# A change to a kernel

A Trainium2 kernel in Tile for eight cores. Each change is traced through the code before it is run; then its result is given, and at the end why.

## The inputs

From the reference program:

~~~python
kernel_name = 'mk_seq_postln_d2_jaxref_r8_a54be9'
~~~

The reference program's inputs, by name, type and shape, before any split over the cores:

~~~text
L0_attn_x: bfloat16 [2, 512, 512]
L0_attn_wq: bfloat16 [512, 4096]
L0_attn_wk: bfloat16 [512, 1024]
L0_attn_wv: bfloat16 [512, 1024]
L0_attn_wo: bfloat16 [4096, 512]
L0_ffn_W_gate: bfloat16 [1376, 512]
L0_ffn_W_up: bfloat16 [1376, 512]
L0_ffn_W_down: bfloat16 [512, 1376]
L1_attn_Wq: bfloat16 [512, 512]
L1_attn_Wk: bfloat16 [512, 128]
L1_attn_Wv: bfloat16 [512, 128]
L1_attn_Wo: bfloat16 [512, 512]
L1_ffn_weight: bfloat16 [512, 512]
L1_ffn_lora_A: bfloat16 [8, 512, 16]
L1_ffn_lora_B: bfloat16 [8, 16, 512]
L1_ffn_gw1: bfloat16 [32, 512]
L1_ffn_gb1: bfloat16 [32]
L1_ffn_ln_gamma: bfloat16 [32]
L1_ffn_ln_beta: bfloat16 [32]
L1_ffn_gw2: bfloat16 [8, 32]
L1_ffn_gb2: bfloat16 [8]
~~~

## The kernel

This version passes the check below.

~~~python
import math
import ml_dtypes
import numpy as np
import concourse.bass as bass
from concourse import mybir
from concourse.kernels.custom_comms.mesh import (
    tile_mesh_allgather_device,
    tile_mesh_alltoall_device,
)
A = mybir.AluOpType
AF = mybir.ActivationFunctionType
AX = mybir.AxisListType
BF = mybir.dt.bfloat16
F32 = mybir.dt.float32
F16 = mybir.dt.float16
RG = [list(range(8))]
ALL8 = ("core_a", "core_b", "hbm")
NEG = -1.0e30
EPS = 1e-5
def input_shard_spec():
    return {
        "L0_attn_wq": (None, ALL8),
        "L0_attn_wk": (None, ALL8),
        "L0_attn_wv": (None, ALL8),
        "L0_ffn_W_gate": ("core_a", ("core_b", "hbm")),
        "L0_ffn_W_up": ("core_a", ("core_b", "hbm")),
        "L0_ffn_W_down": (("core_b", "hbm"), "core_a"),
        "L1_ffn_weight": (ALL8, None),
    }
def _bits(a, half):
    a = a.astype(np.float32)
    return a.astype(np.float16).view(ml_dtypes.bfloat16) if half else a.astype(ml_dtypes.bfloat16)
def _consts():
    parts, off, n = [], {}, 0
    def add(name, a, half=True):
        nonlocal n
        off[name] = (n, n + a.shape[1], half)
        parts.append(_bits(a, half))
        n += a.shape[1]
    p = np.arange(128)
    add("ident", np.eye(128), False)
    add("ident16", np.eye(128))
    r0 = np.zeros((128, 128))
    for d in range(64):
        r0[d + 64, d] = -1.0
        r0[d, d + 64] = 1.0
    add("rot0", r0)
    r1 = np.zeros((128, 128))
    for j in range(4):
        for d in range(8):
            r1[32 * j + d + 8, 32 * j + d] = -1.0
            r1[32 * j + d, 32 * j + d + 8] = 1.0
    add("rot1", r1)
    q, k = p[:, None], p[None, :]
    prev = np.where(k > q, 0.0, NEG)
    own = np.where(k <= q, 0.0, NEG)
    add("mask", np.concatenate([prev, own], 1), False)
    pos = np.arange(512)[None, :]
    inv = 10000.0 ** (-(np.arange(128) % 64) / 64.0)
    add("cos0", np.cos(pos * inv[:, None]))
    add("sin0", np.sin(pos * inv[:, None]))
    kneg = np.zeros((128, 128))
    kneg[0, 16::32] = -1.0
    add("kneg", kneg)
    pick = np.zeros((128, 128))
    for j in range(4):
        pick[32 * j:32 * j + 16] = np.tile(np.repeat(np.eye(16), 4, 1), (1, 2))
    add("pick", pick, False)
    add("experts", np.tile(np.repeat(np.arange(8), 16)[None, :], (128, 1)))
    return np.concatenate(parts, 1), off
def _rank_consts():
    out, off = [], {}
    for r in range(8):
        parts, n = [], 0
        def add(name, a, half=True):
            nonlocal n
            off[name] = (n, n + a.shape[1], half)
            parts.append(_bits(a, half))
            n += a.shape[1]
        pos = np.tile(8 * np.arange(64) + r, 2)
        inv = 1.0 / 500000.0 ** (np.arange(0, 16, 2) / 16.0)
        cos = np.zeros((128, 128))
        sin = np.zeros((128, 128))
        for j in range(4):
            for d in range(16):
                cos[32 * j + d] = np.cos(pos * inv[d % 8])
                sin[32 * j + d] = np.sin(pos * inv[d % 8])
            cos[32 * j + 16] = 1.0
        add("cos1", np.repeat(cos, 4, 1))
        add("sin1", np.repeat(sin, 4, 1))
        add("cosk", cos)
        add("sink", sin)
        kk = (8 * np.arange(16)[None, :] + np.arange(8)[:, None]).reshape(-1)
        qq = 8 * np.arange(16) + r
        mask = np.zeros((128, 128))
        for j in range(4):
            mask[32 * j:32 * j + 16] = np.where(kk[None, :] <= qq[:, None], 0.0, NEG)
        add("mask", mask, False)
        out.append(np.concatenate(parts, 1))
    return np.stack(out), off
def kernel(tc, ins, outs):
    nc = tc.nc
    V, S, G, T = nc.vector, nc.scalar, nc.gpsimd, nc.tensor
    out = outs[0]
    cdata, co = _consts()
    rdata, ro = _rank_consts()
    cdram = nc.inline_tensor(cdata, name="kconst")
    rdram = nc.inline_tensor(rdata, name="krank")
    pool_cm = tc.sbuf_pool(name="main", bufs=1)
    work_cm = tc.sbuf_pool(name="work", bufs=2)
    with pool_cm as pool, work_cm as work:
        l0_cm = tc.sbuf_pool(name="l0", bufs=1)
        l0 = l0_cm.__enter__()
        ones = pool.tile([128, 128], BF, name="ones")
        ones4 = pool.tile([128, 512], BF, name="ones4")
        ones16 = pool.tile([1, 128], F16, name="ones16")
        G.memset(ones16[:], 1.0)
        V.memset(ones[:], 1.0)
        V.memset(ones4[:], 1.0)
        pid = nc.sync.partition_id()
        x_sb = l0.tile([128, 8, 512], BF, name="x_sb")
        xv = ins["L0_attn_x"][:, :, :].rearrange("b (n p) d -> p (b n) d", p=128)
        consts = pool.tile([128, cdata.shape[1]], BF, name="consts")
        nid = co["ident16"][1]
        wk = l0.tile([128, 4, 128], BF, name="wk")
        wv = l0.tile([128, 4, 128], BF, name="wv")
        wq = l0.tile([128, 4, 512], BF, name="wq")
        nc.scalar.dma_start(out=consts[:, 0:nid], in_=cdram[:, 0:nid])
        nc.sync.dma_start(out=x_sb[:, 0:2], in_=xv[:, 0:2])
        nc.sync.dma_start(out=x_sb[:, 2:4], in_=xv[:, 2:4])
        nc.sync.dma_start(out=x_sb[:, 4:6], in_=xv[:, 4:6])
        nc.scalar.dma_start(out=wk[:], in_=ins["L0_attn_wk"][:, :].rearrange("(c p) n -> p c n", p=128))
        nc.scalar.dma_start(out=wq[:], in_=ins["L0_attn_wq"][:, :].rearrange("(c p) n -> p c n", p=128))
        nc.sync.dma_start(out=consts[:, nid:], in_=cdram[:, nid:])
        nc.sync.dma_start(out=x_sb[:, 6:8], in_=xv[:, 6:8])
        nc.sync.dma_start(out=wv[:], in_=ins["L0_attn_wv"][:, :].rearrange("(c p) n -> p c n", p=128))
        def C(name):
            a, b, half = co[name]
            return consts[:, a:b].bitcast(F16) if half else consts[:, a:b]
        ident = C("ident")
        ident16 = C("ident16")
        wg = l0.tile([128, 2, 6, 128], BF, name="wg")
        wd = l0.tile([128, 6, 128], BF, name="wd")
        w1 = l0.tile([64, 512], BF, name="w1")
        G.memset(wd[:, 5], 0.0)
        for m, nm in enumerate(("L0_ffn_W_gate", "L0_ffn_W_up")):
            src = ins[nm]
            nc.sync.dma_start(out=wg[:, m, 0:5], in_=src[0:640, :].rearrange("(k p) d -> p k d", p=128))
            nc.sync.dma_start(out=wg[0:48, m, 5], in_=src[640:688, :])
        nc.sync.dma_start(out=wd[:, 0:5], in_=ins["L0_ffn_W_down"][:, 0:640].rearrange("p (k f) -> p k f", k=5))
        nc.sync.dma_start(out=wd[:, 5, 80:128], in_=ins["L0_ffn_W_down"][:, 640:688])
        nc.sync.dma_start(out=w1[:], in_=ins["L1_ffn_weight"][:, :])
        x_own = pool.tile([128, 512], BF, name="x_own")
        nc.sync.dma_start(
            out=x_own[:],
            in_=ins["L0_attn_x"][:, :, :].rearrange("b (i r) d -> r (b i) d", r=8)[bass.ds(pid, 1)].rearrange("r p d -> (r p) d"),
        )
        wo = pool.tile([128, 32, 512], BF, name="wo")
        wov = ins["L0_attn_wo"][:, :].rearrange("(r h p) n -> p h r n", h=4, p=128)
        wo_rh = wo[:].rearrange("p (r h) n -> p h r n", h=4)
        for h in range(4):
            nc.sync.dma_start(out=wo_rh[:, h], in_=wov[:, h])
        rconst = pool.tile([128, rdata.shape[2]], BF, name="rconst")
        wq1r = pool.tile([128, 4, 512], BF, name="wq1r")
        wk1r = pool.tile([128, 4, 128], BF, name="wk1r")
        wv1 = pool.tile([128, 4, 128], BF, name="wv1")
        wo1 = pool.tile([128, 4, 512], BF, name="wo1")
        lA = pool.tile([128, 4, 8, 16], BF, name="lA")
        lB = pool.tile([128, 512], BF, name="lB")
        gw1 = pool.tile([32, 512], BF, name="gw1")
        gw2 = pool.tile([8, 32], BF, name="gw2")
        gvec = pool.tile([32, 2], BF, name="gvec")
        gvecf = pool.tile([32, 2], F32, name="gvecf")
        brow = pool.tile([1, 40], BF, name="brow")
        def RC(name):
            a, b, half = ro[name]
            return rconst[:, a:b].bitcast(F16) if half else rconst[:, a:b]
        def late_loads(after):
            first = nc.sync.dma_start(out=wq1r[:], in_=ins["L1_attn_Wq"][:, :].rearrange("(c p) n -> p c n", p=128))
            tc.add_manual_dep(
                first.ins, after.ins.name,
                mybir.DependencyInfo(mybir.DependencyClass.Sync, mybir.DependencyReason.DATA))
            with tc.issue_after(first.ins):
                nc.sync.dma_start(out=wk1r[:], in_=ins["L1_attn_Wk"][:, :].rearrange("(c p) n -> p c n", p=128))
                nc.sync.dma_start(out=wv1[:], in_=ins["L1_attn_Wv"][:, :].rearrange("(c p) n -> p c n", p=128))
                nc.sync.dma_start(out=rconst[:], in_=rdram[bass.ds(pid, 1), :, :].rearrange("r p n -> (r p) n"))
                wo1v = ins["L1_attn_Wo"][:, :].rearrange("(g j h d) n -> j h d g n", j=2, h=4, d=16)
                for j in range(2):
                    for h in range(4):
                        nc.sync.dma_start(out=wo1[32 * h + 16 * j:32 * h + 16 * j + 16], in_=wo1v[j, h])
                for c in range(4):
                    nc.sync.dma_start(out=lA[:, c], in_=ins["L1_ffn_lora_A"][:, 128 * c:128 * c + 128, :].rearrange("e p r -> p e r"))
                nc.sync.dma_start(out=lB[:], in_=ins["L1_ffn_lora_B"][:, :, :].rearrange("e r n -> (e r) n"))
                nc.sync.dma_start(out=gw1[:], in_=ins["L1_ffn_gw1"][:, :])
                nc.sync.dma_start(out=gw2[:], in_=ins["L1_ffn_gw2"][:, :])
                nc.sync.dma_start(out=gvec[:, 0:1], in_=ins["L1_ffn_ln_gamma"][:].unsqueeze(1))
                nc.sync.dma_start(out=gvec[:, 1:2], in_=ins["L1_ffn_ln_beta"][:].unsqueeze(1))
                nc.sync.dma_start(out=brow[:, 0:32], in_=ins["L1_ffn_gb1"][:].unsqueeze(0))
                nc.sync.dma_start(out=brow[:, 32:40], in_=ins["L1_ffn_gb2"][:].unsqueeze(0))
        mhalf = pool.tile([128, 1], F32, name="mhalf")
        G.memset(mhalf[:], -0.5)
        mhalf2 = pool.tile([128, 1], F32, name="mhalf2")
        wq1 = pool.tile([128, 4, 2, 4, 4, 32], BF, name="wq1")
        wk1 = pool.tile([128, 4, 2, 4, 32], BF, name="wk1")
        G.memset(wq1[:].rearrange("p a b c d e -> p (a b c d e)"), 0.0)
        G.memset(wk1[:].rearrange("p a b c d -> p (a b c d)"), 0.0)
        mpad = pool.tile([128, 2, 4, 128], F16, name="mpad")
        G.memset(mpad[:].rearrange("p a b c -> p (a b c)"), 0.0)
        ksend = pool.tile([128, 2, 128], F16, name="ksend")
        vsend = pool.tile([128, 8, 17], F16, name="vsend")
        G.memset(vsend[:, :, 16], 1.0)
        def mm(o, l, r, start, stop, **kw):
            return T.matmul(o, l, r, start=start, stop=stop, **kw)
        def keep_warm(dst, k, after):
            with tc.issue_after(after.ins):
                for _ in range(k):
                    mm(dst, ones[:], ones4[:], True, True, skip_group_check=True)
        def halves(t):
            return [t[:, 0:256], t[:, 256:512]]
        def layernorm(ys, outs, split=False):
            st = work.tile([128, 2, 6], F32, tag="ln_st2")
            mv = work.tile([128, 2], F32, tag="ln_mv")
            ve = work.tile([128, 1], F32, tag="ln_ve")
            rs = work.tile([128, 1], F32, tag="ln_rs")
            for hf in range(2):
                V.bn_stats(st[:, hf], ys[hf])
            V.bn_aggr(mv[:], st[:])
            V.tensor_scalar(ve[:], mv[:, 1:2], EPS, None, A.add)
            last = G.tensor_tensor(rs[:], ve[:], mhalf[:], A.pow)
            if split:
                nb = work.tile([128, 1], F32, tag="ln_nb")
                V.scalar_tensor_tensor(nb[:], mv[:, 0:1], -1.0, rs[:], A.mult, A.mult)
                S.activation(outs[0], ys[0], AF.Identity, bias=nb[:], scale=rs[:])
            else:
                V.tensor_scalar(outs[0], ys[0], mv[:, 0:1], rs[:], A.subtract, A.mult)
            V.tensor_scalar(outs[1], ys[1], mv[:, 0:1], rs[:], A.subtract, A.mult)
            return last
        def transpose_x(xn, banks, xT):
            for hf in range(2):
                ps = banks[hf].rearrange("p (c t) -> p c t", c=2)
                for c in range(2):
                    T.transpose(ps[:, c], xn[hf][:, 128 * c:128 * c + 128], ident16)
                (S.copy, V.tensor_copy)[hf](xT[:, 2 * hf:2 * hf + 2], ps)
        def mm2(ys, l, r, start, stop):
            for hf in range(2):
                last = mm(ys[hf], l, r[:, 256 * hf:256 * hf + 256], start, stop)
            return last
        def emit_out(xn):
            ov = out[:, :, :].rearrange("b (i r) d -> (b i) r d", r=8)
            for hf in range(2):
                cols = slice(256 * hf, 256 * hf + 256)
                res = l1.tile([128, 8, 256], BF, name=f"res{hf}")
                tile_mesh_allgather_device(
                    tc, res[:], xn[hf], "R p f -> S p R f", replica_groups=RG, stream=f"out{hf}")
                (nc.sync, nc.scalar)[hf].dma_start(out=ov[:, :, cols], in_=res[:])
        xT = l0.tile([128, 4, 1024], BF, name="xT")
        qT = l0.tile([128, 4, 1024], F16, name="qT")
        kT = l0.tile([128, 1024], F16, name="kT")
        Vs = l0.tile([128, 8, 128], F16, name="Vs")
        wsend = l0.tile([128, 2400], BF, name="wsend")
        wallA = pool.tile([128, 8, 1376], BF, name="wallA")
        wallB = pool.tile([128, 8, 1024], BF, name="wallB")
        gu = wallA[:].rearrange("p r (m f) -> p r m f", m=2)
        dT = wallB[:, :, 0:768].rearrange("p r (k f) -> p r k f", k=6)
        wT = wallB[:, :, 768:1024].rearrange("p r (k f) -> p r k f", k=4)
        gw1T = pool.tile([128, 4, 32], BF, name="gw1T")
        gw2T = pool.tile([32, 8], BF, name="gw2T")
        asend = [l0.tile([128, 8, 128], F16, name=f"asend{p}") for p in range(3)]
        last_send = [l0.tile([128, 8, 64], F16, name=f"last_send{p}") for p in range(2)]
        arecv = [l0.tile([128, 8, 128], F16, name=f"arecv{p}") for p in range(4)]
        sc0 = 1.0 / math.sqrt(128.0)
        with tc.psum_pool(name="ps0", bufs=1) as pp:
            def tp_tile():
                return pp.tile([128, 512], BF, name="tp", tag="tp", bufs=2)[:]
            def mm_tile():
                return pp.tile([128, 512], F32, name="mm", tag="mm", bufs=2)
            def s_tile():
                return pp.tile([128, 512], F32, name="s", tag="s", bufs=2)
            def warm(k):
                for _ in range(k):
                    mm(wps[:], ones[:], ones4[:], True, True)
            wps = pp.tile([128, 512], F32, name="o", tag="o", bufs=2)
            def x_block(n):
                ps = tp_tile()
                for c in range(4):
                    T.transpose(ps[:, 128 * c:128 * c + 128], x_sb[:, n, 128 * c:128 * c + 128], ident)
                src = ps.rearrange("p (c t) -> p c t", c=4)
                dst = xT[:, :, 128 * n:128 * n + 128]
                if n % 2 == 0:
                    V.tensor_copy(dst, src)
                else:
                    S.copy(dst, src)
            def project(ps, w, hf):
                for c in range(4):
                    mm(ps, w(c), xT[:, c, 512 * hf:512 * hf + 512], c == 0, c == 3)
            def rope(ps, dst, hf, scale, add_engine):
                qs = work.tile([128, 512], F16, tag="qs")
                t1 = work.tile([128, 512], F16, tag="t1")
                t2 = work.tile([128, 512], F16, tag="t2")
                S.activation(qs[:], ps, AF.Copy, scale=scale)
                V.tensor_tensor(t1[:], qs[:], C("cos0"), A.mult)
                def rest():
                    rot = mm_tile()
                    mm(rot[:], C("rot0"), qs[:], True, True)
                    V.tensor_tensor(t2[:], rot[:], C("sin0"), A.mult)
                    add_engine.tensor_tensor(dst, t1[:], t2[:], A.add)
                return rest
            def k_piece(hf):
                ps = s_tile()
                project(ps[:], lambda c: wk[:, c], hf)
                return rope(ps[:], kT[:, 512 * hf:512 * hf + 512], hf, 1.0, V)
            def q_piece(h, hf, first=False):
                ps = s_tile() if first else mm_tile()
                project(ps[:], lambda c: wq[:, c, 128 * h:128 * h + 128], hf)
                return rope(ps[:], qT[:, h, 512 * hf:512 * hf + 512], hf, sc0, V if first else G)
            def v_piece(g):
                ps = s_tile()
                for n in range(4):
                    for c in range(4):
                        b = 4 * g + n
                        mm(ps[:, 128 * n:128 * n + 128], xT[:, c, 128 * b:128 * b + 128], wv[:, c], c == 0, c == 3)
                S.copy(Vs[:, 4 * g:4 * g + 4].rearrange("p a b -> p (a b)"), ps[:])
            def w_piece(i):
                ps = tp_tile()
                copy = S.copy if i % 2 else V.tensor_copy
                if i < 2:
                    for k in range(4):
                        T.transpose(ps[:, 128 * k:128 * k + 128], wg[:, i, k], ident)
                    copy(wsend[:, 688 * i:688 * i + 512], ps)
                elif i == 2:
                    for m in range(2):
                        T.transpose(ps[:, 256 * m:256 * m + 128], wg[:, m, 4], ident)
                        T.transpose(ps[:, 256 * m + 128:256 * m + 176], wg[0:48, m, 5], ident[0:48, 0:48])
                    copy(
                        wsend[:, 0:1376].rearrange("p (m f) -> p m f", m=2)[:, :, 512:688],
                        ps.rearrange("p (m f) -> p m f", m=2)[:, :, 0:176])
                elif i == 3:
                    for k in range(4):
                        T.transpose(ps[:, 128 * k:128 * k + 128], wd[:, k], ident)
                    copy(wsend[:, 1376:1888], ps)
                else:
                    for k in range(4, 6):
                        T.transpose(ps[:, 128 * k - 512:128 * k - 384], wd[:, k], ident)
                    for c in range(4):
                        T.transpose(ps[:, 256 + 64 * c:320 + 64 * c], w1[:, 128 * c:128 * c + 128], ident[0:64, 0:64])
                    return copy(wsend[:, 1888:2400], ps)
            units = [(h, m) for h in range(4) for m in range(4)]
            state = {}
            def block_lo(m, i):
                return 128 if m % 2 == 0 and i == 0 else 0
            def scores(u):
                h, m = units[u]
                s = s_tile()
                sv = s[:].rearrange("p (a b) -> p a b", a=2)
                negm = work.tile([128, 2], F32, tag="negm", bufs=4)
                sums = work.tile([128, 2], F32, tag="sums", bufs=4)
                rec = work.tile([128, 2], F32, tag="rec", bufs=4)
                for i in range(2):
                    n, lo = 2 * m + i, block_lo(m, i)
                    mm(sv[:, i, lo:256], qT[:, h, 128 * n:128 * n + 128], kT[:, 128 * n - 128 + lo:128 * n + 128], True, True)
                ms = work.tile([128, 2, 256], F32, tag="ms", bufs=3)
                P = work.tile([128, 2, 256], F16, tag="P", bufs=3)
                Pn = work.tile([128, 2, 256], F16, tag="Pn", bufs=4)
                for i in range(2):
                    lo = block_lo(m, i)
                    V.tensor_tensor_reduce(
                        ms[:, i, lo:256], sv[:, i, lo:256], C("mask")[:, lo:256], -1.0, 3.0e38, A.add, A.min, negm[:, i:i + 1])
                for i in range(2):
                    lo = block_lo(m, i)
                    S.activation(P[:, i, lo:256], ms[:, i, lo:256], AF.Exp, bias=negm[:, i:i + 1], scale=-1.0, accum_out=sums[:, i:i + 1])
                V.reciprocal(rec[:], sums[:])
                for i in range(2):
                    lo = block_lo(m, i)
                    if u >= 13 and i == 1:
                        V.tensor_scalar(Pn[:, i, lo:256], P[:, i, lo:256], rec[:, i:i + 1], None, A.mult)
                    else:
                        G.tensor_scalar(Pn[:, i, lo:256], P[:, i, lo:256], rec[:, i:i + 1], 1.0, A.mult, A.mult)
                state[u] = Pn
            def probs_T(u):
                h, m = units[u]
                Pn = state[u]
                pt = tp_tile()
                pt = pt.bitcast(F16)
                o = block_lo(m, 0)
                PT = work.tile([128, 512], F16, tag="PT", bufs=3)
                for i in range(2):
                    for k in range(block_lo(m, i) // 128, 2):
                        c = 256 * i + 128 * k
                        T.transpose(pt[:, c:c + 128], Pn[:, i, 128 * k:128 * k + 128], ident16)
                V.tensor_copy(PT[:, o:], pt[:, o:])
                state[u] = PT
            def context(u):
                h, m = units[u]
                PT = state.pop(u)
                o = pp.tile([128, 512], F32, name="o", tag="o", bufs=2)[:, 0:256]
                for i in range(2):
                    lo = block_lo(m, i) // 128
                    for k in range(lo, 2):
                        c = 256 * i + 128 * k
                        mm(o[:, 128 * i:128 * i + 128], Vs[:, 2 * m + i - 1 + k], PT[:, c:c + 128], k == lo, k == 1)
                dst, at = (asend[h], 32 * m) if h < 3 else (last_send[m // 2], 32 * (m % 2))
                state["mark"] = S.copy(
                    dst[:].rearrange("p r f -> p f r")[:, at:at + 32, :], o.rearrange("p (i r) -> p i r", r=8))
            def out_proj(a, b, hfs=(0, 1)):
                for hf in hfs:
                    for k in range(a, b):
                        h, r = divmod(k, 8)
                        last = mm(
                            yps[hf], arecv[h][:, r, :],
                            wo[:, 4 * r + h, 256 * hf:256 * hf + 256], False, k == 31)
                return last
            warm(7)
            for n in range(4):
                x_block(n)
                warm(1)
            rest = [k_piece(0), q_piece(0, 0, True)]
            rest.pop(0)()
            for n in range(4, 6):
                x_block(n)
            rest.pop(0)()
            v_piece(0)
            for n in range(6, 8):
                x_block(n)
            kr = k_piece(1)
            fill = {
                0: lambda: (kr(), v_piece(1), w_piece(0)),
                1: lambda: (w_piece(1), w_piece(2)),
                7: lambda: w_piece(3),
                9: lambda: w_piece(4),
            }
            pieces = {0: (0, 1), 1: (1, 0), 3: (1, 1), 5: (2, 0), 7: (2, 1), 8: (3, 0), 10: (3, 1)}
            pend = None
            before = {16: (9, 12), 17: (12, 14), 18: (14, 16), 19: (16, 18)}
            after = {12: (0, 2), 13: (2, 5), 14: (5, 7), 15: (7, 9)}
            def iteration(t):
                nonlocal pend
                if t < 16:
                    scores(t)
                if pend:
                    pend()
                    pend = None
                if t in pieces:
                    pend = q_piece(*pieces[t])
                if t in fill:
                    fill[t]()
                if t == 2:
                    tile_mesh_allgather_device(
                        tc, wallA[:], wsend[:, 0:1376], "R p f -> S p R f", replica_groups=RG, stream="weights")
                if t == 9:
                    tile_mesh_allgather_device(
                        tc, wallB[:], wsend[:, 1376:2400], "R p f -> S p R f", replica_groups=RG, stream="weights2")
                if t in before:
                    out_proj(*before[t])
                if 3 <= t < 19:
                    probs_T(t - 3)
                if t >= 4:
                    context(t - 4)
                if t in after:
                    out_proj(*after[t])
                if t in (17, 19):
                    hf = (t - 17) // 2
                    tile_mesh_alltoall_device(
                        tc, arecv[3][:, :, 64 * hf:64 * hf + 64], last_send[hf][:], replica_groups=RG, stream=f"last{hf}")
                elif t >= 7 and t % 4 == 3:
                    g = (t - 7) // 4
                    tile_mesh_alltoall_device(tc, arecv[g][:], asend[g][:], replica_groups=RG, stream=f"heads{g}")
            for t in range(12):
                iteration(t)
            yps = [mm_tile()[:, 0:256] for _ in range(2)]
            mm2(yps, ident, x_own[:], True, False)
            with tc.manual_schedule(engines={mybir.EngineType.PE}):
                for t in range(12, 20):
                    iteration(t)
            late_loads(state["mark"])
            out_proj(18, 24)
            keep_warm(s_tile()[:], 8, out_proj(24, 32))
            x1 = pool.tile([128, 512], F16, name="x1")
            ln1 = layernorm(yps, halves(x1), split=True)
            x1T = pool.tile([128, 4, 128], F16, name="x1T")
            transpose_x(halves(x1), [tp_tile().bitcast(F16)[:, 0:256] for _ in range(2)], x1T)
        l0_cm.__exit__(None, None, None)
        l1_cm = tc.sbuf_pool(name="l1", bufs=1, reuse_waits="tile")
        l1 = l1_cm.__enter__()
        with tc.psum_pool(name="ps1", bufs=1, reuse_waits="tile") as pp:
            yps = [pp.tile([128, 256], F32, name=f"y{hf}", tag=f"y{hf}")[:] for hf in range(2)]
            mm2(yps, ident, x1[:], True, False)
            hT = l1.tile([128, 12, 128], F16, name="hT")
            for g in range(3):
                pg = pp.tile([128, 4, 128], F32, tag="g", bufs=2)
                pu = pp.tile([128, 4, 128], F32, tag="u", bufs=2)
                for m, ps in enumerate((pg, pu)):
                    for q in range(4):
                        fh, k = divmod(4 * g + q, 6)
                        lo = 128 * k if k < 5 else 560
                        for c in range(4):
                            mm(ps[:, q], gu[:, 4 * fh + c, m, lo:lo + 128], x1T[:, c], c == 0, c == 3)
                sg = work.tile([128, 512], F16, tag="sg")
                S.activation(sg[:], pg[:].rearrange("p a b -> p (a b)"), AF.Silu)
                V.tensor_tensor(hT[:, 4 * g:4 * g + 4].rearrange("p a b -> p (a b)"), pu[:].rearrange("p a b -> p (a b)"), sg[:], A.mult)
                for hf in range(2):
                    for q in range(4):
                        fh, k = divmod(4 * g + q, 6)
                        last = mm(
                            yps[hf], hT[:, 4 * g + q], dT[:, 4 * fh + 2 * hf:4 * fh + 2 * hf + 2, k, :], False, g == 2 and q == 3)
            wps = pp.tile([128, 4, 128], F32, tag="u", bufs=2)
            keep_warm(wps[:].rearrange("p a b -> p (a b)"), 8, last)
            x2 = l1.tile([128, 512], F16, name="x2")
            layernorm(yps, halves(x2), split=True)
            x2T = l1.tile([128, 4, 128], F16, name="x2T")
            gps = pp.tile([128, 512], BF, tag="gw")
            for c in range(4):
                T.transpose(gps[:, 32 * c:32 * c + 32], gw1[:, 128 * c:128 * c + 128], ident[0:32, 0:32])
            T.transpose(gps[0:32, 128:136], gw2[:], ident[0:8, 0:8])
            V.tensor_copy(gw1T[:].rearrange("p a b -> p (a b)"), gps[:, 0:128])
            V.tensor_copy(gw2T[:], gps[0:32, 128:136])
            banks = [
                pp.tile([128, 1024], F16, name="tpa", tag="tp")[:, 0:256],
                pp.tile([128, 4, 128], F32, name="tpb", tag="g", bufs=2)[:].rearrange("p a b -> p (a b)").bitcast(F16)[:, 0:256],
            ]
            transpose_x(halves(x2), banks, x2T)
        with tc.issue_after(ln1.ins):
            for c in range(4):
                for kvh in range(2):
                    G.tensor_copy(
                        wq1[:, c, kvh, :, :, 0:16],
                        wq1r[:, c].rearrange("p (v j h d) -> p v h j d", v=2, j=4, h=4)[:, kvh],
                    )
                G.tensor_copy(wk1[:, c, :, :, 0:16], wk1r[:, c].rearrange("p (v j d) -> p v j d", v=2, j=4))
            PT1 = l1.tile([128, 8, 2, 256], F16, name="PT1")
            PT23 = l1.tile([128, 8, 2, 256], F16, name="PT23")
            for t in (PT1, PT23):
                G.memset(t[:, :, :, 0:64].rearrange("p a b c -> p (a b) c"), 0.0)
            G.tensor_copy(gvecf[:], gvec[:])
        kall = [l1.tile([128, 8, 128], F16, name=f"kall{kvh}") for kvh in range(2)]
        vall = l1.tile([128, 8, 136], F16, name="vall")
        kP = l1.tile([128, 2, 8, 128], F16, name="kP")
        q1T = l1.tile([128, 2, 512], F16, name="q1T")
        qaT = l1.tile([128, 2, 512], F16, name="qaT")
        with tc.psum_pool(name="ps2", bufs=1, reuse_waits="tile") as pp:
            def k_half(kvh):
                kps = pp.tile([128, 128], F32, tag=f"k{kvh}")
                mm(kps[:], C("kneg")[0:1, :], ones16[0:1, :], True, False)
                for c in range(4):
                    mm(kps[:], wk1[:, c, kvh].rearrange("p a b -> p (a b)"), x2T[:, c], False, c == 3)
                ks = work.tile([128, 128], F16, tag="ks")
                S.copy(ks[:], kps[:])
                kr = pp.tile([128, 128], F32, tag="kr")
                mm(kr[:], C("rot1"), ks[:], True, True)
                t1 = work.tile([128, 128], F16, tag="kt1")
                t2 = work.tile([128, 128], F16, tag="kt2")
                V.tensor_tensor(t1[:], ks[:], RC("cosk"), A.mult)
                V.tensor_tensor(t2[:], kr[:], RC("sink"), A.mult)
                V.tensor_tensor(ksend[:, kvh], t1[:], t2[:], A.add)
                tile_mesh_allgather_device(
                    tc, kall[kvh][:], ksend[:, kvh], "R p f -> S p R f", replica_groups=RG, stream=f"keys{kvh}")
            def values():
                vps = pp.tile([128, 128], F32, tag="v")
                for c in range(4):
                    mm(vps[:], x2T[:, c], wv1[:, c], c == 0, c == 3)
                V.tensor_copy(vsend[:, :, 0:16], vps[:].rearrange("p (k d) -> p k d", k=8))
                tile_mesh_allgather_device(
                    tc, vall[:], vsend[:].rearrange("p k d -> p (k d)"), "R (q i) f -> S (R i) q f",
                    sizes={"q": 8, "i": 16}, replica_groups=RG, stream="values")
            def q_half(kvh):
                qps = pp.tile([128, 512], F32, tag="q", bufs=2)
                qv = qps[:].rearrange("p (t h) -> p h t", h=4)
                for h in range(4):
                    for c in range(4):
                        mm(qv[:, h], wq1[:, c, kvh, h].rearrange("p a b -> p (a b)"), x2T[:, c], c == 0, c == 3)
                qs = work.tile([128, 512], F16, tag="qs")
                S.activation(qs[:], qps[:], AF.Copy, scale=0.25)
                rot = pp.tile([128, 512], F32, tag="rot", bufs=2)
                mm(rot[:], C("rot1"), qs[:], True, True)
                t1 = work.tile([128, 512], F16, tag="t1")
                t2 = work.tile([128, 512], F16, tag="t2")
                if kvh == 0:
                    V.tensor_tensor(t1[:], qs[:], RC("cos1"), A.mult)
                    V.tensor_tensor(t2[:], rot[:], RC("sin1"), A.mult)
                    V.tensor_tensor(q1T[:, kvh], t1[:], t2[:], A.add)
                else:
                    rs = work.tile([128, 512], F16, tag="rots")
                    S.copy(rs[:], rot[:])
                    G.tensor_tensor(t1[:], qs[:], RC("cos1"), A.mult)
                    G.tensor_tensor(t2[:], rs[:], RC("sin1"), A.mult)
                    G.tensor_tensor(q1T[:, kvh], t1[:], t2[:], A.add)
            k_half(0)
            q_half(0)
            k_half(1)
            values()
            for kvh in range(2):
                (V.tensor_copy, S.copy)[kvh](
                    kP[:, kvh].rearrange("p q (r i) -> p q r i", r=8),
                    kall[kvh][:].rearrange("p r (q i) -> p q r i", q=8),
                )
            q_half(1)
        PT0 = l1.tile([128, 8, 512], F16, name="PT0")
        ctxn = l1.tile([128, 4, 8, 16], F16, name="ctxn")
        ctxT = l1.tile([128, 4, 128], F16, name="ctxT")
        with tc.psum_pool(name="ps3", bufs=1, reuse_waits="tile") as pp:
            def a_tile():
                return pp.tile([128, 2, 512], F32, name="A", tag="A", bufs=2)
            def b_tile():
                return pp.tile([128, 2, 512], F32, name="B", tag="B", bufs=2)
            def max_tile(kvh, gs, jp):
                a = a_tile()
                segs, o = [], 0
                for g in gs:
                    segs.append((g, o))
                    o += 128 * (g + 1)
                for x, (g, o) in enumerate(segs):
                    for b in range(2):
                        for jj in range(2):
                            rows = slice(64 * jp + 32 * jj, 64 * jp + 32 * jj + 32)
                            mm(a[64 * b:64 * b + 64, jj, o + 128 * g:o + 128 * g + 128], C("pick")[rows, 0:64], RC("mask")[rows],
                               x == 0, True, tile_position=(64 * jp + 32 * jj, 64 * b), skip_group_check=True)
                for (g, o) in segs:
                    for b in range(2):
                        for jj in range(2):
                            j = 2 * jp + jj
                            mm(a[64 * b:64 * b + 64, jj, o:o + 128 * (g + 1)],
                               q1T[32 * j:32 * j + 32, kvh, 256 * b + 64 * g:256 * b + 64 * g + 64],
                               kP[32 * j:32 * j + 32, kvh, 4 * b:4 * b + g + 1, :],
                               False, True, tile_position=(32 * j, 64 * b), skip_group_check=True)
                for (g, o) in segs:
                    dst = mpad[:, kvh, g].rearrange("p (j d) -> p j d", j=4)[:, 2 * jp:2 * jp + 2, 16:17]
                    V.tensor_reduce(dst, a[:, :, o:o + 128 * (g + 1)], AX.X, A.max)
            def max_T(kvh, jp):
                mt = a_tile()
                mtb = mt[:, 0].bitcast(F16)[:, 0:512].rearrange("p (b g c) -> p b g c", b=2, g=4)
                rows = slice(64 * jp, 64 * jp + 64)
                for g in range(4):
                    T.transpose(mtb[rows, :, g], mpad[:, kvh, g, rows], ident16, tile_position=(0, 64 * jp))
                V.tensor_tensor(qaT[rows, kvh], q1T[rows, kvh], mt[rows, 0].bitcast(F16)[:, 0:512], A.add)
            def sc2(o, kvh, j, b, kb):
                mm(o, kP[32 * j:32 * j + 32, kvh, 4 * b + kb, :],
                   qaT[32 * j:32 * j + 32, kvh, 256 * b + 64 * kb:256 * b + 256],
                   False, True, tile_position=(32 * j, 0), skip_group_check=True)
            def mask2(o, j, start):
                rows = slice(32 * j, 32 * j + 32)
                mm(o, RC("mask")[rows], C("pick")[rows], start, True, tile_position=(32 * j, 0), skip_group_check=True)
            def exp_tile(kvh, jp, i, ring=b_tile):
                t = ring()
                at = slice(4 * kvh + 2 * jp, 4 * kvh + 2 * jp + 2)
                for jj in range(2):
                    j = 2 * jp + jj
                    if i == 0:
                        mask2(t[:, jj].rearrange("p (b c) -> p b c", b=2)[:, :, 0:64], j, True)
                    elif i == 1:
                        mask2(t[:, jj, 0:384].rearrange("p (b c) -> p b c", b=2)[:, :, 0:64], j, True)
                    else:
                        for b in range(2):
                            mask2(t[:, jj, 192 * b:192 * b + 128], j, b == 0)
                for b in range(2):
                    for jj in range(2):
                        j = 2 * jp + jj
                        if i == 0:
                            sc2(t[:, jj, 256 * b:256 * b + 256], kvh, j, b, 0)
                        elif i == 1:
                            sc2(t[:, jj, 192 * b:192 * b + 192], kvh, j, b, 1)
                        else:
                            sc2(t[:, jj, 192 * b:192 * b + 64], kvh, j, b, 3)
                            sc2(t[:, jj, 192 * b + 64:192 * b + 192], kvh, j, b, 2)
                if i == 0:
                    return S.activation(PT0[:, at], t[:], AF.Exp)
                else:
                    return S.activation(
                        (PT1, PT23)[i - 1][:, at, :, 64:256], t[:, :, 0:384].rearrange("p j (b c) -> p j b c", b=2), AF.Exp)
            def pv(kvh, jp, ring):
                t = ring()
                o = t[:, 0, 0:136].rearrange("p (j x f) -> p j x f", j=2, x=4)
                first = True
                kv0 = 4 * kvh + 2 * jp
                def one(dst, kv, l, b, kb):
                    nonlocal first
                    mm(dst, l, vall[:, 4 * b + kb, 17 * kv:17 * kv + 17], first, True, skip_group_check=True)
                    first = False
                for j in range(2):
                    kv = kv0 + j
                    for b in range(2):
                        for hf in range(2):
                            one(o[:, j, 2 * b + hf], kv, PT0[:, kv, 256 * b + 128 * hf:256 * b + 128 * hf + 128], b, 0)
                for j in range(2):
                    kv = kv0 + j
                    for b in range(2):
                        one(o[:, j, 2 * b], kv, PT1[:, kv, b, 0:128], b, 1)
                        one(o[:, j, 2 * b + 1], kv, PT1[:, kv, b, 128:256], b, 1)
                for j in range(2):
                    kv = kv0 + j
                    for b in range(2):
                        one(o[:, j, 2 * b + 1], kv, PT23[:, kv, b, 0:128], b, 3)
                        one(o[:, j, 2 * b + 1], kv, PT23[:, kv, b, 128:256], b, 2)
                rec = work.tile([128, 2, 4], F32, tag="rec1")
                V.reciprocal(rec[:], o[:, :, :, 16])
                V.tensor_tensor(
                    ctxn[:, :, kv0:kv0 + 2, :].rearrange("p x j d -> p j x d"), o[:, :, :, 0:16],
                    rec[:].unsqueeze(3).to_broadcast([128, 2, 4, 16]), A.mult)
                return t[:, 1]
            def context_T(n, o):
                for x in range(4):
                    for h in range(4):
                        mm(o[32 * h:32 * h + 32, 32 * x:32 * x + 32], ctxn[:, x, 2 * n:2 * n + 2].rearrange("p j d -> p (j d)"),
                           ident16[:, h::4], True, True, tile_position=(0, 32 * h), skip_group_check=True)
                V.tensor_copy(ctxT[:, n], o[:, 0:128])
            def wo_step(n):
                mm2(yps, ctxT[:, n], wo1[:, n], False, False)
            groups = [(kvh, jp) for kvh in range(2) for jp in range(2)]
            parts = ((1,), (0, 2), (3,))
            with tc.manual_schedule(engines={mybir.EngineType.PE}):
                def step(n, x):
                    if n < 4:
                        max_tile(groups[n][0], parts[x], groups[n][1])
                for x in range(3):
                    step(0, x)
                step(1, 0)
                max_T(*groups[0])
                step(1, 1)
                for n, g in enumerate(groups[:2]):
                    exp_tile(*g, 0)
                    step(n + 1, 2)
                    if n > 0:
                        pv(*groups[n - 1], ring=b_tile)
                    exp_tile(*g, 1)
                    step(n + 2, 0)
                    max_T(*groups[n + 1])
                    step(n + 2, 1)
                    exp_tile(*g, 2)
                exp_tile(*groups[2], 0)
                step(3, 2)
                exp_tile(*groups[2], 1)
                exp_tile(*groups[2], 2)
                max_T(*groups[3])
                pv(*groups[1], ring=a_tile)
                exp_tile(*groups[3], 0)
                exp_tile(*groups[3], 1)
                pv(*groups[2], ring=a_tile)
                ct = a_tile()
                context_T(0, ct[:, 0, 0:128])
                last_exp = exp_tile(*groups[3], 2)
                context_T(1, ct[:, 0, 128:256])
                yps = [t[:, 0, 0:256] for t in (a_tile(), b_tile())]
                mm2(yps, ident, x2[:], True, False)
                context_T(2, ct[:, 1, 0:128])
                o3 = pv(*groups[3], ring=b_tile)
                wo_step(0)
                wo_step(1)
                context_T(3, o3)
                for hf in range(2):
                    for n in (2, 3):
                        mm(yps[hf], ctxT[:, n], wo1[:, n, 256 * hf:256 * hf + 256], False, n == 3)
            with tc.issue_after(last_exp.ins):
                S.activation(mhalf2[:], mhalf[:], AF.Sigmoid)
            x3 = l1.tile([128, 512], F16, name="x3")
            layernorm(yps, halves(x3), split=True)
            x3T = l1.tile([128, 4, 128], F16, name="x3T")
            transpose_x(halves(x3), [t[:, 0].bitcast(F16)[:, 0:256] for t in (a_tile(), b_tile())], x3T)
        with tc.psum_pool(name="ps4", bufs=1, reuse_waits="tile") as pp:
            def pe_order():
                return tc.manual_schedule(engines={mybir.EngineType.PE})
            yps = [pp.tile([128, 256], F32, name=f"y{hf}", tag=f"y{hf}")[:] for hf in range(2)]
            def main_path(c):
                for hf in range(2):
                    mm(yps[hf], x3T[:, c], wT[:, 4 * hf:4 * hf + 4, c, :], False, False)
            with pe_order():
                hp = pp.tile([128, 32], F32, tag="hp")
                mm(hp[:], ones[0:1, :], brow[:, 0:32], True, False)
                for c in range(4):
                    mm(hp[:], x3T[:, c], gw1T[:, c], False, c == 3)
                mm2(yps, ident, x3[:], True, False)
                main_path(0)
                st = work.tile([128, 6], F32, tag="ln_st")
                mv = work.tile([128, 2], F32, tag="ln_mv")
                ve = work.tile([128, 1], F32, tag="ln_ve")
                rs = work.tile([128, 1], F32, tag="ln_rs")
                V.bn_stats(st[:], hp[:])
                V.bn_aggr(mv[:], st[:])
                V.tensor_scalar(ve[:], mv[:, 1:2], EPS, None, A.add)
                G.tensor_tensor(rs[:], ve[:], mhalf[:], A.pow)
                hn = work.tile([128, 32], F16, tag="hn")
                V.tensor_scalar(hn[:], hp[:], mv[:, 0:1], rs[:], A.subtract, A.mult)
                hTp = pp.tile([32, 128], F16, tag="hTp")
                T.transpose(hTp[:], hn[:], ident16)
                hTs = work.tile([32, 128], F16, tag="hTs")
                S.activation(hTs[:], hTp[:], AF.Relu, bias=gvecf[:, 1:2], scale=gvecf[:, 0:1])
                gp = pp.tile([128, 8], F32, tag="gp")
                mm(gp[:], ones[0:1, :], brow[:, 32:40], True, False)
                main_path(1)
                mm(gp[:], hTs[:], gw2T[:], False, True)
                v8 = work.tile([128, 8], F32, tag="v8")
                i8 = work.tile([128, 8], mybir.dt.uint32, tag="i8")
                V.max(v8[:], gp[:])
                V.max_index(i8[:], v8[:], gp[:])
                oh = work.tile([128, 2, 128], BF, tag="oh")
                V.tensor_tensor(
                    oh[:], C("experts").unsqueeze(1).to_broadcast([128, 2, 128]),
                    i8[:, 0:2].unsqueeze(2).to_broadcast([128, 2, 128]), A.is_equal)
                tmp = pp.tile([128, 128], F32, tag="tmp")
                for c in range(4):
                    mm(tmp[:], lA[:, c].rearrange("p e r -> p (e r)"), x3T[:, c], c == 0, c == 3)
                tmps = work.tile([128, 128], F32, tag="tmps")
                S.activation(tmps[:], tmp[:], AF.Copy, scale=1.0 / 16.0)
                cp = pp.tile([128, 2], F32, tag="cp")
                for k in range(2):
                    mm(cp[:, k:k + 1], oh[:, k], ones[:, 0:1], True, True)
                csend = work.tile([128, 2], F32, tag="csend")
                V.tensor_copy(csend[:], cp[:])
                g2 = work.tile([128, 2], F32, tag="g2")
                for k in range(2):
                    S.activation(g2[:, k:k + 1], v8[:, 1 - k:2 - k], AF.Sigmoid, bias=v8[:, k:k + 1], scale=-1.0)
                wx = work.tile([128, 2, 128], F16, tag="wx")
                wtp = pp.tile([128, 2, 128], F32, tag="wtp")
                tw = work.tile([128, 2, 128], F32, tag="tw")
                for k in range(2):
                    V.tensor_scalar(wx[:, k], oh[:, k], g2[:, k:k + 1], None, A.mult)
                    mm(wtp[:, k], wx[:, k], ident16, True, True)
                main_path(2)
                main_path(3)
            call = l1.tile([128, 8, 2], F32, name="call")
            tile_mesh_allgather_device(tc, call[:], csend[:], "R p f -> S p R f", replica_groups=RG)
            V.tensor_tensor(tw[:], wtp[:], tmps[:].unsqueeze(1).to_broadcast([128, 2, 128]), A.mult)
            cnt = work.tile([128, 2], F32, tag="cnt")
            V.tensor_reduce(cnt[:], call[:].rearrange("p r k -> p k r"), AX.X, A.add)
            al = work.tile([128, 2], F32, tag="al")
            V.tensor_scalar(al[:], cnt[:], 384.0, None, A.is_le)
            tw0 = work.tile([128, 128], F32, tag="tw0")
            V.tensor_scalar(tw0[:], tw[:, 0], al[:, 0:1], None, A.mult)
            tws = work.tile([128, 128], F16, tag="tws")
            V.scalar_tensor_tensor(tws[:], tw[:, 1], al[:, 1:2], tw0[:], A.mult, A.add)
            mm2(yps, tws[:], lB[:], False, True)
            x4 = [l1.tile([128, 256], BF, name=f"x4{hf}") for hf in range(2)]
            layernorm(yps, [t[:] for t in x4])
        emit_out([t[:] for t in x4])
        l1_cm.__exit__(None, None, None)
~~~

## The check

Each version is built for the chip and then run in the instruction-level simulator with its race detector on. The run must end, and the outputs must be finite and agree with the reference within bounds. A version can fail by a data race, a semaphore race, a deadlock, NaN or inf, wrong values, a read of memory that it has not written, or a refusal by the build. The simulator fills memory that was never written with NaN and refuses most reads of bytes that still belong to an earlier tile. Tile gives a tile its slot at its first write; tiles of one tag take their slots in the order in which the code first writes them, while other ready work may be reordered; a deadlock over slots is found when the kernel is built.

## Change 1, to the kernel above

~~~diff
--- before.py
+++ after.py
@@ -66,7 +66,7 @@
     for j in range(4):
         pick[32 * j:32 * j + 16] = np.tile(np.repeat(np.eye(16), 4, 1), (1, 2))
     add("pick", pick, False)
-    add("experts", np.tile(np.repeat(np.arange(8), 16)[None, :], (128, 1)))
+    add("experts", np.tile(np.arange(8)[None, :], (128, 1)))
     return np.concatenate(parts, 1), off
 def _rank_consts():
     out, off = [], {}
@@ -789,10 +789,10 @@
                 i8 = work.tile([128, 8], mybir.dt.uint32, tag="i8")
                 V.max(v8[:], gp[:])
                 V.max_index(i8[:], v8[:], gp[:])
-                oh = work.tile([128, 2, 128], BF, tag="oh")
+                oh = work.tile([128, 2, 8], BF, tag="oh")
                 V.tensor_tensor(
-                    oh[:], C("experts").unsqueeze(1).to_broadcast([128, 2, 128]),
-                    i8[:, 0:2].unsqueeze(2).to_broadcast([128, 2, 128]), A.is_equal)
+                    oh[:], C("experts").unsqueeze(1).to_broadcast([128, 2, 8]),
+                    i8[:, 0:2].unsqueeze(2).to_broadcast([128, 2, 8]), A.is_equal)
                 tmp = pp.tile([128, 128], F32, tag="tmp")
                 for c in range(4):
                     mm(tmp[:], lA[:, c].rearrange("p e r -> p (e r)"), x3T[:, c], c == 0, c == 3)
@@ -800,18 +800,18 @@
                 S.activation(tmps[:], tmp[:], AF.Copy, scale=1.0 / 16.0)
                 cp = pp.tile([128, 2], F32, tag="cp")
                 for k in range(2):
-                    mm(cp[:, k:k + 1], oh[:, k], ones[:, 0:1], True, True)
+                    mm(cp[:, k:k + 1], oh[:, k].unsqueeze(2).to_broadcast([128, 8, 16]), ones[:, 0:1], True, True)
                 csend = work.tile([128, 2], F32, tag="csend")
                 V.tensor_copy(csend[:], cp[:])
                 g2 = work.tile([128, 2], F32, tag="g2")
                 for k in range(2):
                     S.activation(g2[:, k:k + 1], v8[:, 1 - k:2 - k], AF.Sigmoid, bias=v8[:, k:k + 1], scale=-1.0)
-                wx = work.tile([128, 2, 128], F16, tag="wx")
+                wx = work.tile([128, 2, 8], F16, tag="wx")
                 wtp = pp.tile([128, 2, 128], F32, tag="wtp")
-                tw = work.tile([128, 2, 128], F32, tag="tw")
+                tw = work.tile([128, 2, 128], F16, tag="tw")
                 for k in range(2):
                     V.tensor_scalar(wx[:, k], oh[:, k], g2[:, k:k + 1], None, A.mult)
-                    mm(wtp[:, k], wx[:, k], ident16, True, True)
+                    mm(wtp[:, k], wx[:, k].unsqueeze(2).to_broadcast([128, 8, 16]), ident16, True, True)
                 main_path(2)
                 main_path(3)
             call = l1.tile([128, 8, 2], F32, name="call")
@@ -821,7 +821,7 @@
             V.tensor_reduce(cnt[:], call[:].rearrange("p r k -> p k r"), AX.X, A.add)
             al = work.tile([128, 2], F32, tag="al")
             V.tensor_scalar(al[:], cnt[:], 384.0, None, A.is_le)
-            tw0 = work.tile([128, 128], F32, tag="tw0")
+            tw0 = work.tile([128, 128], F16, tag="tw0")
             V.tensor_scalar(tw0[:], tw[:, 0], al[:, 0:1], None, A.mult)
             tws = work.tile([128, 128], F16, tag="tws")
             V.scalar_tensor_tensor(tws[:], tw[:, 1], al[:, 1:2], tw0[:], A.mult, A.add)
~~~

### Trace

**Step 1. The diff, in order.**
- `_consts`: `experts` shrinks from 128 to 8 columns. This touches `cdata`, `cdram`, the `consts` tile and `co`.
- `oh` goes from `[128, 2, 128]` to `[128, 2, 8]` BF (tag `oh`, SBUF), and both broadcasts of its compare shrink to match.
- `cp` matmul: the stationary operand becomes `oh[:, k].unsqueeze(2).to_broadcast([128, 8, 16])`.
- `wx` shrinks to `[128, 2, 8]` F16, and its matmul into `wtp` gets the same kind of broadcast stationary.
- `tw` and `tw0` go from F32 to F16.
- PSUM tags, semaphores and engine order are textually unchanged.

**Step 2. Constant layout.** Offsets run: ident 0–128, ident16 128–256, rot0 256–384, rot1 384–512, mask 512–768, cos0 768–1280, sin0 1280–1792, kneg 1792–1920, pick 1920–2048. `experts` is now 2048–2056; before it was 2048–2176. It is added last, so no other offset moves. `nid = co["ident16"][1]` stays 256. The tile is `[128, cdata.shape[1]]`, and the loads cover `0:nid` and `nid:`, so columns 256–2055 are written by the second one. `C("experts")` takes `consts[:, 2048:2056].bitcast(F16)`, which keeps 2-byte elements, and `_bits` stores 0..7 as fp16 bits, exactly. `np.tile(np.arange(8)[None, :], (128, 1))` has shape (128, 8), which fits the concatenation along axis 1. Nothing is left unwritten here.

**Step 3. The compare.** `C("experts").unsqueeze(1)` is [128, 1, 8] and broadcasts to [128, 2, 8]. `i8[:, 0:2].unsqueeze(2)` is [128, 2, 1] and broadcasts to [128, 2, 8]. The output `oh[:]` is [128, 2, 8]. The index is a uint32 from 0 to 7, converted to fp32 and compared with an exact 0..7, so `oh[p, k, e]` is 1 exactly when token p chose expert e in place k. All 16 elements per partition are written. The two inputs start at partition 0, so the quadrant hang of the Vector engine does not arise.

**Step 4. Does the order of the repeated columns match the old one?** The old constant was `np.repeat(np.arange(8), 16)`, so column m stood for expert m // 16. The new view has dims (e: step 1, count 8) and (r: step 0, count 16), with r innermost. Streaming it gives m = 16e + r: m = 0..15 read element 0, m = 64..79 read element 4, and m = 112..127 read element 7. That is the same column order, and it agrees with `lA[:, c].rearrange("p e r -> p (e r)")` and with `lB` loaded as `"e r n -> (e r) n"`.

**Step 5. The count matmul.** K is 128 partitions and the stationary has 8 × 16 = 128 columns; the moving operand is `ones[:, 0:1]`, N = 1. The output `cp[:, k:k + 1]` has 128 partitions. Row m is the sum over p of oh[p, k, m // 16], the same count as before. Stationary and moving are both BF. The two start flags in one bank clear bits but not data, and neither group accumulates further, so k = 1 leaves column 0 alone. The values agree.

**Step 6. Is a zero-step, two-level free pattern legal for the stationary operand?** The SBUF page of the Trainium skill describes an engine operand as one start address with step/count pairs, partitions coming from dim 0 and later dims being element steps. Here dim 0 is one row step per partition, and the later dims are [1, 8] and [0, 16]; zero fits the step field and nothing crosses partitions. The TensorE page also has a three-dim stationary pattern for DoubleRow, so more than one free dim is encodable. Fast weight load is described with four 32-column chunks and a column step from -1023 to 1024; zero lies inside that range, though the page does not say how a two-level pattern is chunked.

One residue remains. Elsewhere in this kernel stationary operands are flattened, for instance `wk1[:, c, kvh].rearrange("p a b -> p (a b)")`, while moving ones are passed with three dims, such as `kP[32 * j:32 * j + 32, kvh, 4 * b:4 * b + g + 1, :]`. A builder check comparing only the second dim of the stationary (8) with the output's 128 partitions would refuse it. No printed line shows such a check, and the moving operand with several free dims is accepted against a flat output, which suggests comparing total sizes. The refusal stays an open possibility, not a finding.

**Step 7. The weight matmul.** `V.tensor_scalar(wx[:, k], oh[:, k], g2[:, k:k + 1], None, A.mult)` reads [128, 8] BF and writes [128, 8] F16 with an fp32 pointer scalar. Both k slices are written before their matmuls read them, as Tile tracks through the tile. The broadcast view still names the tile `wx`, so the dependency is on the same bytes. `wtp[m, n]` = sum over p of wx[p, k, m // 16] · ident16[p, n] = wx[n, k, m // 16]: expert-rank rows by token columns, as before. F16 times F16 goes into F32 PSUM. `wtp[:, k]` is 128 columns at offsets 0 and 128 of one bank, both with start true and no later accumulation.

**Step 8. Does F16 in `tw` and `tw0` lose too much or trip a check?** `tw` = `wtp` (PSUM, F32) × `tmps` (SBUF, F32), written to SBUF F16; only one tensor input is in PSUM, which the PSUM page allows. The narrow write lands in SBUF, not PSUM, so the 4-byte rule does not apply. `tw0` is `tw[:, 0]` times 0 or 1, which adds no rounding. `tws` was already F16 and sums the two terms. `tmps` holds the LoRA product scaled by 1/16, and gates are at most 1; each row has at most one nonzero term because a token's two experts differ. So `tws` is one nonzero rounded value, now rounded in `tw` and exactly carried after. The final value is rounded to F16 once, as it was. No accumulation output is involved: these are elementwise instructions, not reductions. The range is not widened either, since the same term had to fit `tws`.

**Step 9. Order and slots.** `cp`, `wtp` and `tmp` keep their tags and first writes. `oh`, `wx`, `tw` and `tw0` are each allocated once in `work`, all smaller than before. In the manual PE schedule, the instruction order is unchanged: `cp` matmuls, `wtp` matmuls, `main_path(2)`, `main_path(3)`. No new wait cycle can come from this.

**Step 10. Weighing.** Values match element for element, space shrinks, and synchronisation is unchanged. The riskiest new access is the zero-step stationary `oh[:, k].unsqueeze(2).to_broadcast([128, 8, 16])`; its 8 × 16 = 128 columns against `cp[:, k:k + 1]` on 128 partitions close it as to meaning. What could still go wrong is a builder refusal of that operand form. The forecast is a pass, with a build refusal as the main alternative.

Verdict before the run: it passes the check (chance of passing: 77 in 100).

### Result

The version was refused by the build.

~~~text
AssertionError: matmul: the stationary operand (lhsT) lowers to [[16, 128], [1, 8], [0, 16]], which must be a [K, M] pattern with exactly one free dimension (got 3 dims including the partition dim); slice or rearrange lhsT so its free dims merge (the compiler back end: "RHS AP can only have one free dimension")
~~~

## Trying a fix

The message lists the stationary operand as [[16, 128], [1, 8], [0, 16]]: 128 partitions at the 2 × 8 = 16 element row step, 8 experts at step 1, 16 repeats at step 0. Both `oh[:, k].unsqueeze(2).to_broadcast([128, 8, 16])` and the same view of `wx` lower so; the `cp` matmul comes first in the code. Steps 1 and 0 cannot merge, and the build allows one free dimension. Step 6 left a refusal open, but guessed at a comparison of sizes. The change set it off by shrinking `oh` and `wx` and repeating columns inside the matmuls. A repair must store 128 adjacent columns for both matmuls. The Vector writes can do the repeating, since the kernel already gives Vector inputs broadcast views; constant, compare and F16 tiles can stay.

~~~diff
--- before.py
+++ after.py
@@ -794,4 +794,6 @@
                     oh[:], C("experts").unsqueeze(1).to_broadcast([128, 2, 8]),
                     i8[:, 0:2].unsqueeze(2).to_broadcast([128, 2, 8]), A.is_equal)
+                ohw = work.tile([128, 2, 8, 16], BF, tag="ohw")
+                V.tensor_copy(ohw[:], oh[:].unsqueeze(3).to_broadcast([128, 2, 8, 16]))
                 tmp = pp.tile([128, 128], F32, tag="tmp")
                 for c in range(4):
@@ -801,5 +803,5 @@
                 cp = pp.tile([128, 2], F32, tag="cp")
                 for k in range(2):
-                    mm(cp[:, k:k + 1], oh[:, k].unsqueeze(2).to_broadcast([128, 8, 16]), ones[:, 0:1], True, True)
+                    mm(cp[:, k:k + 1], ohw[:, k].rearrange("p e r -> p (e r)"), ones[:, 0:1], True, True)
                 csend = work.tile([128, 2], F32, tag="csend")
                 V.tensor_copy(csend[:], cp[:])
@@ -807,10 +809,10 @@
                 for k in range(2):
                     S.activation(g2[:, k:k + 1], v8[:, 1 - k:2 - k], AF.Sigmoid, bias=v8[:, k:k + 1], scale=-1.0)
-                wx = work.tile([128, 2, 8], F16, tag="wx")
+                wx = work.tile([128, 2, 8, 16], F16, tag="wx")
                 wtp = pp.tile([128, 2, 128], F32, tag="wtp")
                 tw = work.tile([128, 2, 128], F16, tag="tw")
                 for k in range(2):
-                    V.tensor_scalar(wx[:, k], oh[:, k], g2[:, k:k + 1], None, A.mult)
-                    mm(wtp[:, k], wx[:, k].unsqueeze(2).to_broadcast([128, 8, 16]), ident16, True, True)
+                    V.tensor_scalar(wx[:, k], oh[:, k].unsqueeze(2).to_broadcast([128, 8, 16]), g2[:, k:k + 1], None, A.mult)
+                    mm(wtp[:, k], wx[:, k].rearrange("p e r -> p (e r)"), ident16, True, True)
                 main_path(2)
                 main_path(3)
~~~

Both stationary operands now flatten to 128 adjacent columns in the order 16e + r, so counts and gates keep their rows. The new `ohw` takes 512 bytes per partition and buffer and `wx` returns to 512; with F16 `tw` and `tw0` these tiles still need less than before the change. New risks are the Vector copy and `tensor_scalar` with a zero-step input, and a fault hidden behind the refusal. `rec` already uses such a view in `tensor_tensor`, so a pass is expected. Chance of passing: 91 in 100.

The patched version passed the check.

The run confirms that both flattened stationary operands build and that F16 `tw` and `tw0` stay within bounds; the patched version was not run on a chip. The patch cures the fault and keeps the 8-column `experts` and `oh`. It gives up the 8-column `wx` and adds the tile `ohw` and a Vector copy. "must store 128 adjacent columns" is too strong: the message asks for one free dimension, which another constant step also gives.

## Why change 1 failed

The build's rule for a stationary operand decides the case. Two neighbouring free dims of count above 1 can merge only when the outer step equals inner step × inner count; for the broadcast views that product is 0 × 16 = 0, against an outer step of 1. Before the change, `oh[:, k]` and `wx[:, k]` were 128 stored columns in a row, because `np.repeat(np.arange(8), 16)` put the repetition into the data that the compare read.

On a chip. The build refuses this version, so no program exists and nothing reaches a chip.

The trace in hindsight. Step 6 went wrong. It reached the right operand and even noticed that other stationary operands are flattened, then left the refusal as "not a finding". It leaned on the SBUF page's general step/count operand form, on DoubleRow's stationary pattern, and on the moving operand `kP[32 * j:32 * j + 32, kvh, 4 * b:4 * b + g + 1, :]`. None of these shows that an ordinary stationary operand may keep two free dims. The `kP` slice does not even keep several: its blocks are contiguous (outer step 128 = 1 × 128), so they merge into one.

The printed code gave no support for the new form. `wk1[:, c, kvh].rearrange("p a b -> p (a b)")`, `lA[:, c].rearrange("p e r -> p (e r)")` and `ctxn[:, x, 2 * n:2 * n + 2].rearrange("p j d -> p (j d)")` are all flattened. The step also imagined a check of 8 against 128; the real one counts dims.

The column order of step 4 and the rounding argument of step 8 hold: the patched version keeps the column order 16e + r and the F16 `tw` and `tw0`, and it passes. Step 8's range argument is too broad. Where `al` is 0, the F32 term was multiplied by 0 before it reached `tws`, so it never had to fit F16. Now it must fit the F16 `tw` first, and an overflow to infinity there would give NaN when multiplied by 0. The inputs of the passing run did not show this.

To carry over. When a change feeds a matmul's stationary operand through a broadcast or other multi-dim view, write out its [step, count] pairs and check that the free dims merge into one; a zero-step repeat inside a step-1 dim does not merge.
